# A change to a kernel

A Trainium2 kernel in raw Bass. Each change is traced through the code before it is run; then its result is given, and at the end why.

## The inputs

From the reference program:

~~~python
kernel_name = 'mk_lm_tower_d2_tok_ids256_r4_9b1fdd'
~~~

The reference program's inputs, by name, type and shape:

~~~text
x: int32 [1, 2048]
L0_tok_ple_table: float32 [32000, 512]
L0_attn_ln_gamma: float32 [64]
L0_attn_ln_beta: float32 [64]
L0_attn_in_proj_w: float32 [256, 64]
L0_attn_conv_w: float32 [128, 1, 4]
L0_attn_conv_b: float32 [128]
L0_attn_x_proj_w: float32 [36, 128]
L0_attn_dt_proj_w: float32 [128, 4]
L0_attn_dt_proj_b: float32 [128]
L0_attn_A_log: float32 [128, 16]
L0_attn_D: float32 [128]
L0_attn_out_proj_w: float32 [64, 128]
L0_attn_gate_w: float32 [64, 64]
L0_attn_gate_b: float32 [64]
L0_ffn_w1s: float32 [255, 64]
L0_ffn_b1s: float32 [255]
L0_ffn_w2s: float32 [255, 64, 64]
L0_ffn_b2s: float32 [255, 64]
L1_attn_Wq: float32 [64, 512]
L1_attn_bq: float32 [512]
L1_attn_Wk: float32 [64, 512]
L1_attn_bk: float32 [512]
L1_attn_Wv: float32 [64, 512]
L1_attn_bv: float32 [512]
L1_attn_Wu: float32 [512, 64]
L1_attn_bu: float32 [64]
L1_ffn_gate_w: float32 [64, 16]
L1_ffn_gate_b: float32 [16]
L1_ffn_w1: float32 [16, 64, 128]
L1_ffn_b1: float32 [16, 128]
L1_ffn_w2: float32 [16, 128, 64]
L1_ffn_b2: float32 [16, 64]
L1_ffn_gamma: float32 [64]
L1_ffn_beta: float32 [64]
~~~

## The kernel

This version passes the check below. Parts that the changes do not touch are left out, as marked.

~~~python
from contextlib import ExitStack
import concourse.bass as bass
from concourse import mybir
F32 = mybir.dt.float32
F32R = mybir.dt.float32r
BF16 = mybir.dt.bfloat16
I32 = mybir.dt.int32
U32 = mybir.dt.uint32
ALU = mybir.AluOpType
ACT = mybir.ActivationFunctionType
AX_X = mybir.AxisListType.X
P = 128
SEED = 1
BANK = 512
NEG = -1.0e30
class Steps:
    def __init__(self, eng, sem):
        self.eng, self.sem, self.n = eng, sem, 0
    def did(self, ins):
        ins.then_inc(self.sem, 1)
        self.n += 1
        return self.n
    def after(self, n=None):
        self.eng.wait_ge(self.sem, self.n if n is None else n)
def tower_kernel(nc, a, out):
    T = a["x"].shape[1]
    V, HID = a["L0_tok_ple_table"].shape
    E = a["L0_attn_gate_w"].shape[0]
    LAYER = 3
    NT = T // P
    NCH = T // BANK
    TPC = BANK // P
    DI = a["L0_attn_D"].shape[0]
    DS = a["L0_attn_A_log"].shape[1]
    KC = a["L0_attn_conv_w"].shape[2]
    RK = a["L0_attn_dt_proj_w"].shape[1]
    NH = a["L1_attn_Wq"].shape[1] // E
    NP = NH // 2
    NE = a["L1_ffn_gate_w"].shape[1]
    FF = a["L1_ffn_w1"].shape[2]
    ND = a["L0_ffn_w1s"].shape[0]
    NDP = ND + 1
    DL = NDP.bit_length() - 1
    NL = 2 ** (DL - 1)
    BLK = 32
    TS = -(-(T // BLK + NL) // (P // BLK * 8)) * 8
    NB = TS * (P // BLK)
    SH = BLK.bit_length() - 1
    QN = [NL >> (2 * q) for q in range(DL // 2)]
    PL = E + DL
    EPS = 1e-5
    with ExitStack() as ctx:
        def sb(name, shape, dt=F32):
            return ctx.enter_context(nc.sbuf_tensor(name, shape, dt))
        def sem(name):
            return ctx.enter_context(nc.semaphore(name))
        ps = ctx.enter_context(nc.psum_tensor("ps", [P, 8, BANK], F32))
        with nc.sbuf_tensor("arena", [P, 26 * 1024 + 64], F32) as arena:
# ... lines 59 to 70 left out
                v = v.bitcast(dt)
            if len(shape) == 2:
                return v
            names = "abcd"[:len(shape) - 1]
            return v.rearrange(f"p ({' '.join(names)}) -> p {' '.join(names)}", **dict(zip(names[1:], shape[2:])))
        ident = sb("ident", [P, P])
        nident = sb("nident", [P, P])
        identb = sb("identb", [P, P], BF16)
        mask_q = sb("mask_q", [P, P], BF16)
        mask_k = sb("mask_k", [P, P], BF16)
        sel = sb("sel", [96, 32, P], BF16)
        iota_e = sb("iota_e", [P, NE])
        iota_b = sb("iota_b", [P, 2])
        onesb = sb("onesb", [P, P], BF16)
        before = sb("before", [P, P], BF16)
# ... lines 86 to 90 left out
        xn = sb("xn", [P, NT, E])
# ... lines 92 to 96 left out
        rows = sb("rows", [P, NT], U32)
# ... lines 98 to 139 left out
        step_v = sem("vector_step")
# ... lines 141 to 146 left out
        s_ident = sem("identity_ready")
# ... lines 148 to 192 left out
        ls = part("tree", [P, NT, DL])
        pw = part("tree", [P, NT, DL])
        pay = part("tree", [P, NT, PL])
        offs = part("tree", [1, NB * len(QN)], I32)
        cnt = part("tree", [P, NL], I32)
        nbf, cumend, base, onesf = [sq[:, k * NL // E:(k + 1) * NL // E, :].rearrange("p c e -> p (c e)")
                                    for k in range(4)]
        slot = part("tree", [P, NT])
        idf2 = part("tree", [P, 2, NT])
        cnt_row = part("tree", [1, NB], I32)
        slot_i = part("tree", [P, 3, NT], I32)
# ... lines 204 to 211 left out
        rank = part("tree", [P, NT, NL])
        taken["tree"] = tw0
        ob = part("tree", [P, TS, E])
        taken["tree"] = tw0 + NT * NDP
        xsb = part("tree", [P, TS, PL])
# ... lines 217 to 220 left out
        slots_x = nc.dram_tensor("slots_x", (P * TS, PL), F32, kind="Internal").ap()
        slots_y = nc.dram_tensor("slots_y", (P * TS, E), F32, kind="Internal").ap()
# ... lines 223 to 230 left out
        s_pw = sem("tree_path_weights")
        s_pm = sem("tree_node_weights")
# ... lines 233 to 239 left out
        s_rkp = sem("ranks_in_psum")
        s_slot = sem("slots_ready")
# ... lines 242 to 244 left out
        s_pay = sem("payload_ready")
        s_scat = sem("payload_scattered")
        s_xs = sem("sorted_tokens_loaded")
        s_z = sem("z_ready")
        s_tz = sem("z_turned")
        s_zt = sem("turned_z_in_sbuf")
        s_blk = sem("tile_of_blocks_done")
        s_ob = sem("results_in_sbuf")
# ... lines 253 to 276 left out
        on = sb("on", [P, TPC, E])
# ... lines 278 to 318 left out
        HR = 8
# ... lines 320 to 354 left out
        UNITS = [(h, ic) for h in range(2) for ic in range(NCH)]
        NSTEP = sum(4 * (ic + 1) for _, ic in UNITS)
        FIRST = [sum(4 * (ic + 1) for _, ic in UNITS[:n]) for n in range(len(UNITS) + 1)]
        NU = len(UNITS)
        ns_of = lambda n: 4 * (UNITS[(n + 1) % NU][1] + 1)
        LEAD = 6
        LAG = 5
        VB = (3, 4, 6)
        step_at = lambda n, kk: kk * max(ns_of(n) - LEAD, 4) // ns_of(n)
        turn_at = lambda n: max(step_at(n, ns_of(n) - 1) + 2, 5)
        PREP = {2: {4: 0, 8: 1}, 3: {4: 2, 8: 3}}
        block = ctx.enter_context(nc.Block())
        @block.sync
        def _(sp):
            def load(dst, src, s):
                sp.dma_start(dst, src).then_inc(s, 16)
# ... lines 371 to 382 left out
            ):
                load(dst, src, s_wm)
            sp.wait_ge(s_zero, 1)
            for t0 in range(0, TS, TS // 4):
                load(slots_x.rearrange("(p t) d -> p t d", t=TS)[:, t0:t0 + TS // 4, :],
                     zeros[:, :].rearrange("p (t d) -> p t d", d=PL), s_zf)
            sp.wait_ge(s_wpad, 1)
            row = lambda ap: ap.rearrange("(o n) -> o n", o=1)
            m = "L1_attn_"
# ... lines 392 to 407 left out
            ):
                load(dst, src, s_we)
            sp.wait_ge(s_tpad, 1)
            m = "L0_ffn_"
            for dst, src in (
# ... lines 413 to 417 left out
            for q, n in enumerate(QN):
                load(w2q[q][0:E, :].rearrange("p (n o) -> p n o", o=E),
                     a[m + "w2s"][n - 1:2 * n - 1].rearrange("n d o -> d n o"), s_w2n)
                for h in range(2):
                    load(w2q[q][E:P, :].rearrange("p (n h o) -> p n h o", h=2, o=E)[:, :, h, :],
                         a[m + "w2s"][n // 2 - 1:n - 1].rearrange("n d o -> d n o"), s_w2n)
            sp.wait_ge(s_scat, NT * 16)
            load(xsb[:, :, :], slots_x.rearrange("(p t) d -> p t d", t=TS), s_xs)
            sp.wait_ge(s_ob, TS // 2 + SEED)
            load(slots_y.rearrange("(p t) d -> p t d", t=TS), ob[:, :, :], s_obs)
            sp.wait_ge(s_fin, 1)
            sp.dma_start(out.rearrange("b (c p) d -> p (b c) d", p=P), xn[:, :, :]).then_inc(s_out, 16)
            sp.wait_ge(s_out, 16)
        N_WM, N_WA, N_WE, N_WT, N_W2 = 13 * 16, 8 * 16, 9 * 16, 5 * 16, 3 * (DL // 2) * 16
        @block.gpsimd
        def _(pool):
# ... lines 434 to 436 left out
            pool.affine_select(out=ident[:, :], in_=ident[:, :], compare_op=ALU.not_equal, fill=1.0,
                               base=0, pattern=[[-1, P]], channel_multiplier=1).then_inc(s_ident, 1)
            pool.wait_ge(s_ident, 1)
            for t in (wqk[E:P], wv[E:P], gw[E:P], b2[:, :]):
                st.did(pool.memset(t, 0.0))
# ... lines 442 to 517 left out
            def weights(h, slot):
                pool.tensor_copy(wh[:, slot, :, :], wqk[:, :, h * E:(h + 1) * E]).then_inc(s_qs, 1)
                pool.tensor_copy(wuh[:, slot, :], wu[:, h, :]).then_inc(s_qs, 1)
            def head_values(h, slot):
                pool.tensor_copy(vh[:, slot, :, 0:E], vall[:, :, h * E:(h + 1) * E]).then_inc(s_vh, 1)
# ... lines 523 to 558 left out
        def _(pe):
            for s in (s_op, s_mt, s_av, s_pj, s_blk, s_tz, s_m2, s_ytp):
                pe.sem_inc(s, SEED)
            def turn_tokens(k):
                pe.wait_ge(s_xn, k + 1)
                for c in range(NT):
                    last = pe.transpose(ps[0:E, c // TPC, (c % TPC) * P:(c % TPC + 1) * P], xn[:, c, :], ident[:, :])
                    if c % TPC == TPC - 1:
                        last.then_inc(s_xtp, 1)
# ... lines 568 to 607 left out
            with pe.Fori(0, NCH) as c:
                for s in range(DS):
                    mv = bc[:, bass.ds(c * BANK, BANK)]
                    pe.wait_ge(s_dbu, (c * DS + s - 1 if s >= 2 else c * DS) + SEED)
                    pe.matmul(ps[:, s % 2, :], sel[:, s, :], mv, start=True, stop=True).then_inc(s_bb, 1)
                    pe.wait_ge(s_hc, (c * DS + s - 1 if s >= 2 else c * DS) + SEED)
                    pe.matmul(ps[:, 2 + s % 2, :], sel[:, DS + s, :], mv, start=True, stop=True).then_inc(s_cb, 1)
                pe.wait_ge(s_y, c + 1 + SEED)
                pe.matmul(ps[0:E, bass.ds(4 + c, 1), :].rearrange("p o n -> p (o n)"), woT[:, :], yb[:, 1, :],
                          start=True, stop=True).then_inc(s_op, 1)
            for c in range(NCH):
# ... lines 619 to 621 left out
                for r in range(TPC):
                    last = pe.transpose(ps[:, c % 2, r * E:(r + 1) * E], mo[:, c % 2, r * P:(r + 1) * P], ident[0:E, 0:E])
                last.then_inc(s_mt, 1)
            turn_tokens(1)
            pe.wait_ge(s_wt, N_WT)
# ... lines 627 to 635 left out
            pe.wait_ge(s_sce, NT // 2)
            pe.matmul(ps[:, 6, 0:NL], onesb[:, :], pre[:, NT - 1, :], start=True, stop=True).then_inc(s_cnt, 1)
            for c in range(NT):
                dst = ps[:, c // TPC, (c % TPC) * NL:(c % TPC + 1) * NL]
                m = pe.matmul(dst, before[:, :], ohb[:, c, :], start=True, stop=c == 0)
                if c:
                    m = pe.matmul(dst, onesb[:, :], pre[:, c - 1, :], start=False, stop=True)
            m.then_inc(s_rkp, 1)
            pe.wait_ge(s_lc, 1)
            for k in range(2):
                m = pe.matmul(ps[0:1, 7, k * P:(k + 1) * P], nbf[:, k:k + 1], ident[:, :], start=True, stop=True)
# ... lines 647 to 649 left out
            pe.wait_ge(s_sce, NT // 2)
            pe.wait_ge(s_pm, 1)
            for k in range(2):
                for c in range(NT):
# ... lines 654 to 660 left out
                    m = pe.matmul(ps[:, 4 + c // 8, (c % 8) * E:(c % 8 + 1) * E], pmT[:, k, c * P:(c + 1) * P],
                                  b2n[:, k, :], start=(k == 0), stop=(k == 1))
            m.then_inc(s_sum, 1)
            pe.wait_ge(s_w2n, N_W2)
            BT, NQ = P // BLK, len(QN)
            place = [pe.alloc_register(f"place{i}") for i in range(BT * NQ)]
            with pe.Fori(0, TS // 8) as it:
                for v in range(9):
                    if v < 8:
                        pe.wait_ge(s_zt, (it * 8 + v - 1 if v >= 2 else it * 8) + SEED)
                        pe.wait_ge(s_z, it * 8 + v + 1)
                        for q in range(NQ):
                            m = pe.matmul(ps[:, v % 2, q * P:(q + 1) * P],
                                          zz[:, v % 2, 2 * q:2 * q + 2, :].rearrange("p k e -> p (k e)"),
                                          ident[:, :], start=True, stop=True)
                        m.then_inc(s_tz, 1)
                    if v >= 1:
                        w = v - 1
                        pe.load(place, offs[0:1, bass.ds(it * (8 * BT * NQ) + w * BT * NQ, BT * NQ)])
                        if w % 2 == 0:
                            pe.wait_ge(s_ob, (it * 4 + w // 2 - 1 if w >= 4 else it * 4) + SEED)
                        pe.wait_ge(s_zt, it * 8 + w + 1 + SEED)
                        for b in range(BT):
                            for q in range(NQ):
                                o = pe.snap(place[b * NQ + q], min_val=0, max_val=(QN[q] - 1) * E)
                                m = pe.matmul(ps[0:BLK, 2 + (w // 2) % 2, ((w % 2) * BT + b) * E:((w % 2) * BT + b + 1) * E],
                                              zt[:, w % 2, q, b * BLK:(b + 1) * BLK], w2q[q][:, bass.ds(o, E)],
                                              start=(q == 0), stop=(q == NQ - 1))
                        m.then_inc(s_blk, 1)
            turn_tokens(2)
            pe.wait_ge(s_xt, 3 * NCH)
            pe.wait_ge(s_wa, N_WA)
            def prep(u, slot, c):
                pe.wait_ge(s_ql, u + SEED)
                pe.matmul(ps[:, 5, :], wh[:, slot, :, :].rearrange("p t e -> p (t e)"), xt[:, c * BANK:(c + 1) * BANK],
                          start=True, stop=True).then_inc(s_qkp, 1)
            def scores_max(p, n, k):
# ... lines 698 to 705 left out
                if g >= 3:
                    pe.wait_ge(s_mxd, p * NSTEP + g - (1 if g in (4, 5) else 2) + SEED)
                m = pe.matmul(ps[:, g % 3, 0:w], q1[:, h, q0:q0 + P], k1[:, h, jc * BANK:jc * BANK + w],
                              start=True, stop=jc < ic)
# ... lines 710 to 712 left out
            def turn_max(p, n):
                pe.wait_ge(s_mx4, p * NU + n + 1 + SEED)
                if n >= 1:
                    pe.wait_ge(s_hd, p * NU + n - 1 + SEED)
                for r in range(TPC):
                    m = pe.matmul(ps[0:2, 7, r * P:(r + 1) * P], mhl[:, n % 2, r, :], nident_r[:, :],
                                  start=True, stop=True)
                m.then_inc(s_mrp, 1)
            def scores_turned(p, n, k):
# ... lines 722 to 724 left out
                bank = 3 + g % 2
                pe.wait_ge(s_ex, (p * NSTEP + g - 1 if g >= 2 else p * NSTEP) + SEED)
                qs = slice(ic * BANK + lo, (ic + 1) * BANK)
                pe.matmul(ps[:, bank, lo:BANK], k1[:, h, k * P:(k + 1) * P], q1[:, h, qs], start=True, stop=False)
# ... lines 729 to 733 left out
            def values(p, n, k):
                h, ic = UNITS[n]
                g = FIRST[n] + k
                lo = max(0, k - 4 * ic) * P
                if k == 0:
                    pe.wait_ge(s_ot, p * NU + n + SEED)
                    if ic == 0:
                        pe.wait_ge(s_vh, p * 2 + h + 1)
                pe.wait_ge(s_ex, p * NSTEP + g + 1 + SEED)
                m = pe.matmul(ps[0:E + 1, 6, lo:BANK], vh[:, h, k, :], pt[g % 4][:, lo:BANK],
                              start=(k == 0), stop=(k == 4 * ic + 3))
                m.then_inc(s_av, 1)
            def project(p, n):
                pe.wait_ge(s_ot, p * NU + n + 1 + SEED)
                pe.wait_ge(s_hd, p * NU + n + SEED)
                for r in range(TPC):
                    m = pe.matmul(ps[:, 7, r * (E + 1):(r + 1) * (E + 1)], ot[:, r * P:(r + 1) * P],
                                  wuh[:, UNITS[n][0], :], start=True, stop=True)
                m.then_inc(s_pj, 1)
# ... lines 753 to 817 left out
            def up(c, e, first):
                g = c * NE + e
                if e >= 2 or not first:
                    pe.wait_ge(s_rl, g - 1 + SEED)
                for k in range(2):
                    m = pe.matmul(ps[:, e % 2, :], w1p[:, k, e * FF:(e + 1) * FF], x1[:, bass.ds(c * BANK, BANK)],
                                  start=(k == 0), stop=(k == 1))
                m.then_inc(s_m1, 1)
                if e >= 2 or not first:
                    pe.wait_ge(s_hg, g - 1 + SEED)
                pe.matmul(ps[:, 2 + e % 2, :], sel[:, e, :], bc[:, bass.ds(c * BANK, BANK)],
                          start=True, stop=True).then_inc(s_gb, 1)
            def down(c, w):
                if w % 2:
                    pe.wait_ge(s_hlp, c * (NE // 2) + w // 2 + 1)
                else:
                    pe.wait_ge(s_hld, c * (NE // 2) + w // 2 + 1)
                for k in range(2):
                    m = pe.matmul(ps[:, 4, :], w2p[:, w, :, :].rearrange("p k e -> p (k e)"), hp[:, k, w % HR, :],
                                  start=False, stop=(w == NE - 1 and k == 1))
                m.then_inc(s_m2, 1)
            def finish(c):
                pe.wait_ge(s_yt, c + 1 + SEED)
                pe.wait_ge(s_ya, c + SEED)
                for r in range(TPC):
                    m = pe.matmul(ps[:, 5, r * E:(r + 1) * E], yt[:, r * P:(r + 1) * P], ident2[:, :],
                                  start=True, stop=True)
                m.then_inc(s_ytp, 1)
            def chunk(c, before, first):
                for e in range(NE):
                    up(c, e, first)
                    if e == LAG:
                        pe.wait_ge(s_yt, c + SEED)
                        pe.matmul(ps[:, 4, :], b2[:, :], gT[:, bass.ds(c * BANK, BANK)], start=True, stop=False)
                    if e >= LAG:
                        down(c, e - LAG)
                    elif not first:
                        down(before, NE - LAG + e)
                    if e == LAG + 1 and not first:
                        finish(before)
# ... lines 858 to 861 left out
                down(NCH - 1, w)
            finish(NCH - 1)
        @block.scalar
        def _(act):
            for s in (s_zt, s_ex, s_ot, s_yt):
                act.sem_inc(s, SEED)
            def ln_std(k):
                act.wait_ge(s_var, k + 1)
                act.activation(stat[:, 3, :], stat[:, 2, :], ACT.Sqrt).then_inc(s_std, 1)
            def turned(k):
                for c in range(NCH):
                    act.wait_ge(s_xtp, k * NCH + c + 1)
                    act.activation(xt[0:E, c * BANK:(c + 1) * BANK], ps[0:E, c, :], ACT.Copy).then_inc(s_xt, 1)
            act.wait_ge(s_wm, N_WM)
            act.activation(neg_a[:, :], alog[:, :], ACT.Exp).then_inc(step_s, 1)
            act.wait_ge(step_s, 1)
            act.mul(neg_a[:, :], neg_a[:, :], -1.0).then_inc(step_s, 1)
            act.wait_ge(s_pad, 1)
            act.wait_ge(s_wps, 1)
            for dst, src in (
# ... lines 882 to 885 left out
            ):
                last = act.activation(dst, src, ACT.Copy)
            last.then_inc(s_wsb, 1)
            act.wait_ge(s_wdp, 1)
            act.activation(wdelta[:, :], ps[:, 6, 0:DI], ACT.Copy).then_inc(s_wds, 1)
# ... lines 891 to 906 left out
            for c in range(NCH):
                act.wait_ge(s_dlp, c + 1)
                act.activation(spl[:, c, :], ps[:, 6 + c % 2, :], ACT.Abs, bias=dtb[:, :]).then_inc(s_abs, 1)
            for c in range(NCH):
                act.wait_ge(s_abs, c + 1)
                act.activation(spl[:, c, :], spl[:, c, :], ACT.Exp, scale=-1.0).then_inc(step_s, 1)
            for c in range(NCH):
                act.wait_ge(step_s, 3 + c)
                act.activation(spl[:, c, :], spl[:, c, :], ACT.Ln, bias=1.0).then_inc(s_ln1, 1)
            act.wait_ge(s_zf, 4 * 16)
            with act.Fori(0, NCH) as c:
                for s in range(DS):
                    if s == 0:
                        act.wait_ge(s_dcur, c + 1)
                    act.wait_ge(s_scan, (c * DS + s - 1 if s >= 2 else c * DS) + SEED)
                    act.activation(dA[:, s % 2, :], dcur[:, :], ACT.Exp,
                                   scale=neg_a[:, s:s + 1]).then_inc(s_da, 1)
# ... lines 924 to 926 left out
            turned(1)
            for b in range(NT // 2):
                act.wait_ge(s_sc, 2 * b + 2)
                act.activation(sc[:, 2 * b:2 * b + 2, 0:ND],
                               ps[:, (4 + b) % 8, :].rearrange("p (c n) -> p c n", n=NDP)[:, :, 0:ND], ACT.Copy)\
                   .then_inc(s_sce, 1)
            act.wait_ge(s_ls, 1)
            act.activation(ls[:, :, :], ls[:, :, :], ACT.Abs).then_inc(s_pw, 1)
            act.wait_ge(s_pw, 1)
            act.activation(pw[:, :, :], ls[:, :, :], ACT.Gelu).then_inc(s_pw, 1)
            for b in range(8):
                act.wait_ge(s_pmp, b + 1)
                act.activation(pmT[:, b // 4, (b % 4) * BANK:(b % 4 + 1) * BANK], ps[:, b, :], ACT.Copy)\
                   .then_inc(s_pmT, 1)
            act.wait_ge(s_sum, 1)
            with act.Fori(0, TS // 8) as it:
                for v in range(8):
                    act.wait_ge(s_tz, it * 8 + v + 1 + SEED)
                    act.wait_ge(s_blk, (it * 8 + v - 1 if v >= 2 else it * 8) + SEED)
                    act.activation(zt[:, v % 2, :, :].rearrange("p q s -> p (q s)"), ps[:, v % 2, :], ACT.Copy)\
                       .then_inc(s_zt, 1)
            ln_std(3)
            turned(2)
            def hi_parts(u, slot, c):
                cs = slice(c * BANK, (c + 1) * BANK)
                act.wait_ge(s_qkp, u + 1)
                act.activation(q1[0:E, slot, cs], ps[0:E, 5, :], ACT.Copy, scale=float(E) ** -0.5)
                act.activation(k1[0:E, slot, cs], ps[E:P, 5, :], ACT.Copy).then_inc(s_qh, 1)
            for c in range(NCH):
                hi_parts(c, 0, c)
                for t in range(c * TPC, (c + 1) * TPC):
                    act.wait_ge(s_vp, t + 1)
                    act.activation(vall[:, t, :], ps[:, VB[t % 3], :], ACT.Copy).then_inc(s_va, 1)
            def pair(p, last):
                for n, (h, ic) in enumerate(UNITS):
                    for k in range(4 * (ic + 1)):
# ... lines 963 to 967 left out
                        act.wait_ge(s_st, p * NSTEP + g + 1)
                        act.wait_ge(s_av, (p * NSTEP + g - 3 if g >= 4 else p * NSTEP) + SEED)
                        act.activation(pt[g % 4][:, lo:BANK], ps[:, 3 + g % 2, lo:BANK], ACT.Exp).then_inc(s_ex, 1)
                    act.wait_ge(s_av, p * NSTEP + FIRST[n + 1] + SEED)
                    act.wait_ge(s_pj, p * NU + n + SEED)
# ... lines 973 to 986 left out
            act.wait_ge(s_d, 1)
            act.activation(tw[:, 1, :], tw[:, 0, :], ACT.Exp).then_inc(s_e, 1)
            act.wait_ge(s_gp0, 1)
            for c in range(NCH):
# ... lines 991 to 994 left out
            def hidden_hi(c, w, first):
                act.wait_ge(s_hg, c * NE + w + 1 + SEED)
                if w >= HR or not first:
                    act.wait_ge(s_m2, c * NE + w - HR + 1 + SEED)
                act.activation(hp[:, 0, w % HR, :], hg[:, w % 4, :], ACT.Copy).then_inc(s_hh, 1)
            def summed(c):
                act.wait_ge(s_m2, c * NE + NE + SEED)
                act.wait_ge(s_ytp, c + SEED)
                act.activation(yt[:, :], ps[:, 4, :], ACT.Copy).then_inc(s_yt, 1)
            def chunk(c, before, first):
                for e in range(NE):
                    act.wait_ge(s_m1, c * NE + e + 1)
                    if e >= 2 or not first:
                        act.wait_ge(s_hg, c * NE + e - 1 + SEED)
                    act.activation(hr[:, e % 2, :], ps[:, e % 2, :], ACT.Relu, bias=b1T[:, e:e + 1]).then_inc(s_rl, 1)
                    if e >= 1:
                        hidden_hi(c, e - 1, first)
                    elif not first:
                        hidden_hi(before, NE - 1, False)
                    if e == LAG and not first:
                        summed(before)
# ... lines 1016 to 1022 left out
        def _(dve):
# ... lines 1024 to 1027 left out
            def wide(col):
                return col.unsqueeze(2).to_broadcast([P, NT, E])
            def layernorm(src, dst, k):
                st.after()
                st.did(dve.tensor_reduce(stat[:, 0, :], src, AX_X, ALU.add))
                st.after()
                st.did(dve.tensor_scalar(stat[:, 0, :], stat[:, 0, :], -1.0 / E, None, ALU.mult))
                st.after()
                st.did(dve.tensor_tensor(cen[:, :, :], src, wide(stat[:, 0, :]), ALU.add))
                st.after()
                st.did(dve.tensor_tensor(sq[:, :, :], cen[:, :, :], cen[:, :, :], ALU.mult))
                st.after()
                st.did(dve.tensor_reduce(stat[:, 1, :], sq[:, :, :], AX_X, ALU.add))
                st.after()
                dve.tensor_scalar(stat[:, 2, :], stat[:, 1, :], 1.0 / E, EPS, ALU.mult, ALU.add).then_inc(s_var, 1)
                dve.wait_ge(s_std, k + 1)
                st.did(dve.reciprocal(stat[:, 4, :], stat[:, 3, :]))
                st.after()
                st.did(dve.tensor_tensor(dst, cen[:, :, :], wide(stat[:, 4, :]), ALU.mult))
# ... lines 1047 to 1093 left out
            for c in range(NCH):
# ... lines 1095 to 1098 left out
                dve.wait_ge(s_u, c + 1)
                dve.tensor_tensor(du[:, cs], delta[:, cs], u[:, cs], ALU.mult).then_inc(s_dl, 1)
            dve.wait_ge(s_dl, NCH)
            dve.wait_ge(s_zg, NCH + 1)
            n0 = st.n
            with dve.Fori(0, NCH) as c:
                cd = bass.ds(c * BANK, BANK)
                dve.tensor_copy(dcur[:, :], delta[:, cd]).then_inc(s_dcur, 1)
                for s in range(DS + 1):
                    if s < DS:
                        dve.wait_ge(s_bb, c * DS + s + 1)
                        dve.tensor_tensor(dbu[:, s % 2, :], du[:, cd], ps[:, s % 2, :], ALU.mult).then_inc(s_dbu, 1)
                    if s >= 1:
                        dve.wait_ge(s_cb, c * DS + s)
                        dve.wait_ge(s_scan, c * DS + s + SEED)
                        dve.wait_ge(s_yac, c * (DS - 1) + (max(1, s - 5) if s >= 5 else 0) + SEED)
                        dve.tensor_tensor(hc[:, (s - 1) % 4, :], hs[:, s - 1, 1:BANK + 1], ps[:, 2 + (s - 1) % 2, :],
                                          ALU.mult).then_inc(s_hc, 1)
                    if s < DS:
                        dve.wait_ge(s_da, c * DS + s + 1)
# ... lines 1119 to 1121 left out
                        dve.tensor_tensor_scan(hs[:, s, 1:BANK + 1], dA[:, s % 2, :], dbu[:, s % 2, :],
                                               hs[:, s, 0:1], ALU.mult, ALU.add).then_inc(s_scan, 1)
                dve.wait_ge(s_hc, c * DS + DS + SEED)
                dve.tensor_copy(hs[:, :, 0:1], hs[:, :, BANK:BANK + 1]).then_inc(s_h1, 1)
# ... lines 1126 to 1129 left out
                dve.wait_ge(s_op, c + SEED)
                dve.tensor_tensor(yb[:, 1, :], yb[:, 0, :], sz[:, cd], ALU.mult).then_inc(s_y, 1)
            st.n = n0 + NCH
            for c in range(NCH + 1):
# ... lines 1134 to 1142 left out
                    dve.tensor_tensor(hv, hv, ps[:, (c - 1) % 2, 0:TPC * E].rearrange("p (r e) -> p r e", e=E), ALU.add)\
                       .then_inc(s_h1, 1)
            dve.wait_ge(s_h1, 2 * NCH + SEED)
            layernorm(h1[:, :, :], xn[:, :, :], 2)
            st.after()
            dve.sem_inc(s_xn, 1)
            st.did(dve.memset(mk[:, :, 0:1], 1.0))
            st.did(dve.memset(mk[:, :, ND:NDP], 0.0))
            dve.wait_ge(s_sce, NT // 2)
            st.did(dve.memset(sc[:, :, ND:NDP], 0.0))
            for i in range(DL - 1):
                lo, n = 2 ** i - 1, 2 ** i
                kids = mk[:, :, 2 * lo + 1:2 * lo + 1 + 2 * n].rearrange("p c (n h) -> p c n h", h=2)
# ... lines 1156 to 1171 left out
            st.after()
            for i in range(DL):
                lo, n = 2 ** i - 1, 2 ** i
                st.did(dve.tensor_reduce(ls[:, :, DL - 1 - i:DL - i].rearrange("p c o -> p (c o)"), sc[:, :, lo:lo + n],
                                         AX_X, ALU.add))
            st.after()
            dve.sem_inc(s_ls, 1)
            st.did(dve.memset(onesf[:, :], 1.0))
            dve.wait_ge(s_cnt, 1)
            st.did(dve.tensor_scalar(cnt[:, :], ps[:, 6, 0:NL], float(BLK - 1), None, ALU.add))
            st.after()
            st.did(dve.tensor_scalar(cnt[:, :], cnt[:, :], SH, None, ALU.logical_shift_right))
            st.after()
            st.did(dve.tensor_copy(nbf[:, :], cnt[:, :]))
            st.after()
            st.did(dve.tensor_tensor_scan(cumend[:, :], onesf[:, :], nbf[:, :], 0.0, ALU.mult, ALU.add))
            st.after()
            st.did(dve.tensor_tensor(base[:, :], cumend[:, :], nbf[:, :], ALU.subtract))
            st.after()
            st.did(dve.tensor_scalar(base[:, :], base[:, :], float(BLK), None, ALU.mult))
            dve.wait_ge(s_const, 1)
            for k in range(2):
                st.after()
                st.did(dve.tensor_scalar(onesf[:, :], cumend[:, :], iota_b[:, k:k + 1], None, ALU.is_le))
                st.after()
                st.did(dve.tensor_reduce(nbf[:, k:k + 1], onesf[:, :], AX_X, ALU.add))
            st.after()
            dve.tensor_scalar(nbf[:, 0:2], nbf[:, 0:2], float(NL - 1), None, ALU.min).then_inc(s_lc, 1)
            dve.wait_ge(s_rkp, 1)
            for c in range(NCH):
                st.did(dve.tensor_tensor(rank[:, c * TPC:(c + 1) * TPC, :], ps[:, c, :].rearrange("p (r n) -> p r n", n=NL),
                                         base[:, :].unsqueeze(1).to_broadcast([P, TPC, NL]), ALU.add))
            st.after()
            st.did(dve.tensor_tensor(rank[:, :, :], rank[:, :, :], leaf, ALU.mult))
            st.after()
# ... lines 1207 to 1215 left out
            st.after()
            st.did(dve.scalar_tensor_tensor(slot[:, :], idf2[:, 1, :], float(TS), idf2[:, 0, :], ALU.mult, ALU.add))
            st.after()
            st.did(dve.tensor_copy(rows[:, :], slot[:, :]))
            st.after()
            dve.sem_inc(s_slot, 1)
            dve.wait_ge(s_lr, 1)
            st.did(dve.tensor_copy(cnt_row, ps[0:1, 7, 0:NB]))
            offq = offs[:, :].rearrange("p (b q) -> p b q", q=len(QN))
            for q in range(len(QN)):
                st.after()
                st.did(dve.tensor_scalar(offq[:, :, q], cnt_row, 2 * q, E.bit_length() - 1,
                                         ALU.logical_shift_right, ALU.logical_shift_left))
            st.after()
            dve.sem_inc(s_offs, 1)
            dve.wait_ge(s_pw, 2)
            for i in range(DL):
                lo, n = 2 ** i - 1, 2 ** i
                st.did(dve.tensor_tensor(sc[:, :, lo:lo + n], mk[:, :, lo:lo + n],
                                         pw[:, :, DL - 1 - i:DL - i].to_broadcast([P, NT, n]), ALU.mult))
            st.after()
            dve.sem_inc(s_pm, 1)
            st.did(dve.tensor_copy(pay[:, :, 0:E], xn[:, :, :]))
            st.did(dve.tensor_copy(pay[:, :, E:PL], pw[:, :, :]))
            st.after()
            dve.sem_inc(s_pay, 1)
            dve.wait_ge(s_sum, 1)
            for k in range(2):
                hv = h1[:, 8 * k:8 * k + 8, :]
                st.did(dve.tensor_tensor(hv, hv, ps[:, 4 + k, :].rearrange("p (r e) -> p r e", e=E), ALU.add))
            dve.wait_ge(s_xs, 16)
            with dve.Fori(0, TS // 8) as it:
                for v in range(10):
                    if v < 8:
                        dve.wait_ge(s_tz, (it * 8 + v - 1 if v >= 2 else it * 8) + SEED)
                        xv = xsb[:, bass.ds(it * 8 + v, 1), :]
                        dve.tensor_tensor(zz[:, v % 2, :, :], xv[:, :, 0:E].to_broadcast([P, DL, E]),
                                          xv[:, :, E:PL].rearrange("p o k -> p (o k)").unsqueeze(2).to_broadcast([P, DL, E]),
                                          ALU.mult).then_inc(s_z, 1)
                    if v % 2 == 1 and v >= 3:
                        w = (v - 3) // 2
                        dve.wait_ge(s_blk, it * 8 + 2 * w + 2 + SEED)
                        pv = ps[0:BLK, 2 + w % 2, :].rearrange("p (t b e) -> p t b e", t=2, e=E)
                        for b in range(P // BLK):
                            last = dve.tensor_copy(ob[b * BLK:(b + 1) * BLK, bass.ds(it * 8 + 2 * w, 2), :], pv[:, :, b, :])
                        last.then_inc(s_ob, 1)
            dve.wait_ge(s_res, NT * 16)
            st.did(dve.tensor_tensor(h1[:, :, :], h1[:, :, :], res[:, :, :], ALU.add))
            st.after()
            dve.sem_inc(s_h2, 1)
            layernorm(h1[:, :, :], xn[:, :, :], 3)
# ... lines 1267 to 1271 left out
            def lo_parts(u, slot, c):
                cs = slice(c * BANK, (c + 1) * BANK)
                dve.wait_ge(s_qh, u + 1)
                dve.scalar_tensor_tensor(q1[E:P, slot, cs], ps[0:E, 5, :], float(E) ** -0.5,
                                         q1[0:E, slot, cs].bitcast(F32), ALU.mult, ALU.subtract)
                dve.tensor_tensor(k2[0:E, slot, cs], ps[E:P, 5, :], k1[0:E, slot, cs].bitcast(F32), ALU.subtract)\
                   .then_inc(s_ql, 1)
            def take_max(p, n, at=None):
                h, ic = UNITS[n % NU]
                ns = 4 * (ic + 1)
                for k in range(ns):
# ... lines 1283 to 1287 left out
                    dve.wait_ge(s_sm, p * NSTEP + g + 1)
                    dve.tensor_reduce(mx[:, n % 2, r, jc:jc + 1], ps[:, g % 3, 0:w], AX_X, ALU.max).then_inc(s_mxd, 1)
                dve.wait_ge(s_mxd, p * NSTEP + n // NU * NSTEP + FIRST[n % NU] + ns + SEED)
                u = p * NU + n
                dve.tensor_reduce(mx4[:, n % 2, :], mx[:, n % 2, :, 0:ic + 1], AX_X, ALU.max).then_inc(s_mh, 1)
                dve.wait_ge(s_mh, 2 * u + 1)
                dve.tensor_copy(mhl[:, n % 2, :, 0], mx4[:, n % 2, :]).then_inc(s_mh, 1)
# ... lines 1295 to 1297 left out
            def max_row(p, n):
                h, ic = UNITS[n % NU]
                cs = slice(ic * BANK, (ic + 1) * BANK)
                dve.wait_ge(s_mrp, p * NU + n + 1)
                dve.tensor_copy(q2[E:E + 2, h, cs], ps[0:2, 7, :]).then_inc(s_mr, 1)
# ... lines 1303 to 1413 left out
            def hidden_lo(c, w, first):
                dve.wait_ge(s_hh, c * NE + w + 1 + SEED)
                if w >= HR or not first:
                    dve.wait_ge(s_m2, c * NE + w - HR + 1 + SEED)
                dve.tensor_tensor(hp[:, 1, w % HR, :], hg[:, w % 4, :], hp[:, 0, w % HR, :].bitcast(F32),
                                  ALU.subtract).then_inc(s_hld, 1)
            def add_chunk(c):
                dve.wait_ge(s_ytp, c + 1 + SEED)
                xv = xn[:, bass.ds(c * TPC, TPC), :]
                dve.tensor_tensor(xv, xv, ps[:, 5, 0:TPC * E].rearrange("p (r e) -> p r e", e=E), ALU.add)\
                   .then_inc(s_ya, 1)
# ... lines 1425 to 1451 left out
_INS = ['x', 'L0_tok_ple_table', 'L0_attn_ln_gamma', 'L0_attn_ln_beta', 'L0_attn_in_proj_w', 'L0_attn_conv_w',
# ... lines 1453 to 1457 left out
def kernel(**inputs):
# ... lines 1459 to 1464 left out
    for name in _INS:
        v = _np.ascontiguousarray(inputs[name])
        arrays[f"in_{name}"] = v
        args[name] = nc.dram_tensor(f"in_{name}", v.shape, _mybir.dt.from_np(v.dtype), kind="ExternalInput").ap()
    t = inputs["x"].shape[1]
    d = inputs["L0_attn_gate_w"].shape[0]
    out = nc.dram_tensor("out_h", (1, t, d), _mybir.dt.float32, kind="ExternalOutput").ap()
# ... lines 1472 to 1475 left out
~~~

## The check

Each version is built for the chip and then run in the instruction-level simulator with its race detector on. The run must end, and the outputs must be finite and agree with the reference within bounds. A version can fail by a data race, a semaphore race, a deadlock, NaN or inf, wrong values, a read of memory that it has not written, or a refusal by the build. The simulator fills memory that was never written with NaN and refuses most reads of bytes that still belong to an earlier tile.

## Change 1, to the kernel above

~~~diff
--- before.py
+++ after.py
@@ -43,7 +43,8 @@
     DL = NDP.bit_length() - 1
     NL = 2 ** (DL - 1)
     BLK = 32
-    TS = -(-(T // BLK + NL) // (P // BLK * 8)) * 8
+    UT = 16
+    TS = -(-(T // BLK + NL) // (P // BLK * UT)) * UT
     NB = TS * (P // BLK)
     SH = BLK.bit_length() - 1
     QN = [NL >> (2 * q) for q in range(DL // 2)]
@@ -74,6 +75,7 @@
             names = "abcd"[:len(shape) - 1]
             return v.rearrange(f"p ({' '.join(names)}) -> p {' '.join(names)}", **dict(zip(names[1:], shape[2:])))
         ident = sb("ident", [P, P])
+        spare = sb("spare", [P, 8])
         nident = sb("nident", [P, P])
         identb = sb("identb", [P, P], BF16)
         mask_q = sb("mask_q", [P, P], BF16)
@@ -422,6 +424,7 @@
                     load(w2q[q][E:P, :].rearrange("p (n h o) -> p n h o", h=2, o=E)[:, :, h, :],
                          a[m + "w2s"][n // 2 - 1:n - 1].rearrange("n d o -> d n o"), s_w2n)
             sp.wait_ge(s_scat, NT * 16)
+            sp.wait_ge(s_pm, 1)
             load(xsb[:, :, :], slots_x.rearrange("(p t) d -> p t d", t=TS), s_xs)
             sp.wait_ge(s_ob, TS // 2 + SEED)
             load(slots_y.rearrange("(p t) d -> p t d", t=TS), ob[:, :, :], s_obs)
@@ -664,11 +667,11 @@
             pe.wait_ge(s_w2n, N_W2)
             BT, NQ = P // BLK, len(QN)
             place = [pe.alloc_register(f"place{i}") for i in range(BT * NQ)]
-            with pe.Fori(0, TS // 8) as it:
-                for v in range(9):
-                    if v < 8:
-                        pe.wait_ge(s_zt, (it * 8 + v - 1 if v >= 2 else it * 8) + SEED)
-                        pe.wait_ge(s_z, it * 8 + v + 1)
+            with pe.Fori(0, TS // UT) as it:
+                for v in range(UT + 1):
+                    if v < UT:
+                        pe.wait_ge(s_zt, (it * UT + v - 1 if v >= 2 else it * UT) + SEED)
+                        pe.wait_ge(s_z, it * UT + v + 1)
                         for q in range(NQ):
                             m = pe.matmul(ps[:, v % 2, q * P:(q + 1) * P],
                                           zz[:, v % 2, 2 * q:2 * q + 2, :].rearrange("p k e -> p (k e)"),
@@ -676,10 +679,10 @@
                         m.then_inc(s_tz, 1)
                     if v >= 1:
                         w = v - 1
-                        pe.load(place, offs[0:1, bass.ds(it * (8 * BT * NQ) + w * BT * NQ, BT * NQ)])
+                        pe.load(place, offs[0:1, bass.ds(it * (UT * BT * NQ) + w * BT * NQ, BT * NQ)])
                         if w % 2 == 0:
-                            pe.wait_ge(s_ob, (it * 4 + w // 2 - 1 if w >= 4 else it * 4) + SEED)
-                        pe.wait_ge(s_zt, it * 8 + w + 1 + SEED)
+                            pe.wait_ge(s_ob, (it * (UT // 2) + w // 2 - 1 if w >= 4 else it * (UT // 2)) + SEED)
+                        pe.wait_ge(s_zt, it * UT + w + 1 + SEED)
                         for b in range(BT):
                             for q in range(NQ):
                                 o = pe.snap(place[b * NQ + q], min_val=0, max_val=(QN[q] - 1) * E)
@@ -865,13 +868,17 @@
         def _(act):
             for s in (s_zt, s_ex, s_ot, s_yt):
                 act.sem_inc(s, SEED)
+            def table(func, k):
+                act.activation(spare[:, k:k + 1], ident[:, 0:1], func)
             def ln_std(k):
+                table(ACT.Sqrt, k)
                 act.wait_ge(s_var, k + 1)
                 act.activation(stat[:, 3, :], stat[:, 2, :], ACT.Sqrt).then_inc(s_std, 1)
             def turned(k):
                 for c in range(NCH):
                     act.wait_ge(s_xtp, k * NCH + c + 1)
                     act.activation(xt[0:E, c * BANK:(c + 1) * BANK], ps[0:E, c, :], ACT.Copy).then_inc(s_xt, 1)
+            act.wait_ge(s_ident, 1)
             act.wait_ge(s_wm, N_WM)
             act.activation(neg_a[:, :], alog[:, :], ACT.Exp).then_inc(step_s, 1)
             act.wait_ge(step_s, 1)
@@ -930,23 +937,23 @@
                 act.activation(sc[:, 2 * b:2 * b + 2, 0:ND],
                                ps[:, (4 + b) % 8, :].rearrange("p (c n) -> p c n", n=NDP)[:, :, 0:ND], ACT.Copy)\
                    .then_inc(s_sce, 1)
+            table(ACT.Gelu, 6)
             act.wait_ge(s_ls, 1)
-            act.activation(ls[:, :, :], ls[:, :, :], ACT.Abs).then_inc(s_pw, 1)
-            act.wait_ge(s_pw, 1)
             act.activation(pw[:, :, :], ls[:, :, :], ACT.Gelu).then_inc(s_pw, 1)
             for b in range(8):
                 act.wait_ge(s_pmp, b + 1)
                 act.activation(pmT[:, b // 4, (b % 4) * BANK:(b % 4 + 1) * BANK], ps[:, b, :], ACT.Copy)\
                    .then_inc(s_pmT, 1)
             act.wait_ge(s_sum, 1)
-            with act.Fori(0, TS // 8) as it:
-                for v in range(8):
-                    act.wait_ge(s_tz, it * 8 + v + 1 + SEED)
-                    act.wait_ge(s_blk, (it * 8 + v - 1 if v >= 2 else it * 8) + SEED)
+            with act.Fori(0, TS // UT) as it:
+                for v in range(UT):
+                    act.wait_ge(s_tz, it * UT + v + 1 + SEED)
+                    act.wait_ge(s_blk, (it * UT + v - 1 if v >= 2 else it * UT) + SEED)
                     act.activation(zt[:, v % 2, :, :].rearrange("p q s -> p (q s)"), ps[:, v % 2, :], ACT.Copy)\
                        .then_inc(s_zt, 1)
             ln_std(3)
             turned(2)
+            table(ACT.Exp, 7)
             def hi_parts(u, slot, c):
                 cs = slice(c * BANK, (c + 1) * BANK)
                 act.wait_ge(s_qkp, u + 1)
@@ -1146,6 +1153,7 @@
             layernorm(h1[:, :, :], xn[:, :, :], 2)
             st.after()
             dve.sem_inc(s_xn, 1)
+            st.did(dve.tensor_copy(pay[:, :, 0:E], xn[:, :, :]))
             st.did(dve.memset(mk[:, :, 0:1], 1.0))
             st.did(dve.memset(mk[:, :, ND:NDP], 0.0))
             dve.wait_ge(s_sce, NT // 2)
@@ -1175,6 +1183,8 @@
                 st.did(dve.tensor_reduce(ls[:, :, DL - 1 - i:DL - i].rearrange("p c o -> p (c o)"), sc[:, :, lo:lo + n],
                                          AX_X, ALU.add))
             st.after()
+            st.did(dve.scalar_tensor_tensor(ls[:, :, :], ls[:, :, :], -1.0, ls[:, :, :], ALU.mult, ALU.max))
+            st.after()
             dve.sem_inc(s_ls, 1)
             st.did(dve.memset(onesf[:, :], 1.0))
             dve.wait_ge(s_cnt, 1)
@@ -1189,6 +1199,33 @@
             st.did(dve.tensor_tensor(base[:, :], cumend[:, :], nbf[:, :], ALU.subtract))
             st.after()
             st.did(dve.tensor_scalar(base[:, :], base[:, :], float(BLK), None, ALU.mult))
+            dve.wait_ge(s_rkp, 1)
+            st.after()
+            for c in range(NCH):
+                st.did(dve.tensor_tensor(rank[:, c * TPC:(c + 1) * TPC, :], ps[:, c, :].rearrange("p (r n) -> p r n", n=NL),
+                                         base[:, :].unsqueeze(1).to_broadcast([P, TPC, NL]), ALU.add))
+            st.after()
+            st.did(dve.tensor_tensor(rank[:, :, :], rank[:, :, :], leaf, ALU.mult))
+            st.after()
+            st.did(dve.tensor_reduce(slot[:, :], rank[:, :, :], AX_X, ALU.add))
+            st.after()
+            st.did(dve.tensor_copy(slot_i[:, 0, :], slot[:, :]))
+            st.after()
+            st.did(dve.tensor_scalar(slot_i[:, 1, :], slot_i[:, 0, :], P.bit_length() - 1, None, ALU.logical_shift_right))
+            st.did(dve.tensor_scalar(slot_i[:, 2, :], slot_i[:, 0, :], P - 1, None, ALU.bitwise_and))
+            st.after()
+            st.did(dve.tensor_copy(idf2[:, 0, :], slot_i[:, 1, :]))
+            st.did(dve.tensor_copy(idf2[:, 1, :], slot_i[:, 2, :]))
+            st.after()
+            st.did(dve.scalar_tensor_tensor(slot[:, :], idf2[:, 1, :], float(TS), idf2[:, 0, :], ALU.mult, ALU.add))
+            st.after()
+            st.did(dve.tensor_copy(rows[:, :], slot[:, :]))
+            st.after()
+            dve.sem_inc(s_slot, 1)
+            dve.wait_ge(s_pw, 1)
+            st.did(dve.tensor_copy(pay[:, :, E:PL], pw[:, :, :]))
+            st.after()
+            dve.sem_inc(s_pay, 1)
             dve.wait_ge(s_const, 1)
             for k in range(2):
                 st.after()
@@ -1197,28 +1234,6 @@
                 st.did(dve.tensor_reduce(nbf[:, k:k + 1], onesf[:, :], AX_X, ALU.add))
             st.after()
             dve.tensor_scalar(nbf[:, 0:2], nbf[:, 0:2], float(NL - 1), None, ALU.min).then_inc(s_lc, 1)
-            dve.wait_ge(s_rkp, 1)
-            for c in range(NCH):
-                st.did(dve.tensor_tensor(rank[:, c * TPC:(c + 1) * TPC, :], ps[:, c, :].rearrange("p (r n) -> p r n", n=NL),
-                                         base[:, :].unsqueeze(1).to_broadcast([P, TPC, NL]), ALU.add))
-            st.after()
-            st.did(dve.tensor_tensor(rank[:, :, :], rank[:, :, :], leaf, ALU.mult))
-            st.after()
-            st.did(dve.tensor_reduce(slot[:, :], rank[:, :, :], AX_X, ALU.add))
-            st.after()
-            st.did(dve.tensor_copy(slot_i[:, 0, :], slot[:, :]))
-            st.after()
-            st.did(dve.tensor_scalar(slot_i[:, 1, :], slot_i[:, 0, :], P.bit_length() - 1, None, ALU.logical_shift_right))
-            st.did(dve.tensor_scalar(slot_i[:, 2, :], slot_i[:, 0, :], P - 1, None, ALU.bitwise_and))
-            st.after()
-            st.did(dve.tensor_copy(idf2[:, 0, :], slot_i[:, 1, :]))
-            st.did(dve.tensor_copy(idf2[:, 1, :], slot_i[:, 2, :]))
-            st.after()
-            st.did(dve.scalar_tensor_tensor(slot[:, :], idf2[:, 1, :], float(TS), idf2[:, 0, :], ALU.mult, ALU.add))
-            st.after()
-            st.did(dve.tensor_copy(rows[:, :], slot[:, :]))
-            st.after()
-            dve.sem_inc(s_slot, 1)
             dve.wait_ge(s_lr, 1)
             st.did(dve.tensor_copy(cnt_row, ps[0:1, 7, 0:NB]))
             offq = offs[:, :].rearrange("p (b q) -> p b q", q=len(QN))
@@ -1228,36 +1243,31 @@
                                          ALU.logical_shift_right, ALU.logical_shift_left))
             st.after()
             dve.sem_inc(s_offs, 1)
-            dve.wait_ge(s_pw, 2)
             for i in range(DL):
                 lo, n = 2 ** i - 1, 2 ** i
                 st.did(dve.tensor_tensor(sc[:, :, lo:lo + n], mk[:, :, lo:lo + n],
                                          pw[:, :, DL - 1 - i:DL - i].to_broadcast([P, NT, n]), ALU.mult))
             st.after()
             dve.sem_inc(s_pm, 1)
-            st.did(dve.tensor_copy(pay[:, :, 0:E], xn[:, :, :]))
-            st.did(dve.tensor_copy(pay[:, :, E:PL], pw[:, :, :]))
-            st.after()
-            dve.sem_inc(s_pay, 1)
             dve.wait_ge(s_sum, 1)
             for k in range(2):
                 hv = h1[:, 8 * k:8 * k + 8, :]
                 st.did(dve.tensor_tensor(hv, hv, ps[:, 4 + k, :].rearrange("p (r e) -> p r e", e=E), ALU.add))
             dve.wait_ge(s_xs, 16)
-            with dve.Fori(0, TS // 8) as it:
-                for v in range(10):
-                    if v < 8:
-                        dve.wait_ge(s_tz, (it * 8 + v - 1 if v >= 2 else it * 8) + SEED)
-                        xv = xsb[:, bass.ds(it * 8 + v, 1), :]
+            with dve.Fori(0, TS // UT) as it:
+                for v in range(UT + 2):
+                    if v < UT:
+                        dve.wait_ge(s_tz, (it * UT + v - 1 if v >= 2 else it * UT) + SEED)
+                        xv = xsb[:, bass.ds(it * UT + v, 1), :]
                         dve.tensor_tensor(zz[:, v % 2, :, :], xv[:, :, 0:E].to_broadcast([P, DL, E]),
                                           xv[:, :, E:PL].rearrange("p o k -> p (o k)").unsqueeze(2).to_broadcast([P, DL, E]),
                                           ALU.mult).then_inc(s_z, 1)
                     if v % 2 == 1 and v >= 3:
                         w = (v - 3) // 2
-                        dve.wait_ge(s_blk, it * 8 + 2 * w + 2 + SEED)
+                        dve.wait_ge(s_blk, it * UT + 2 * w + 2 + SEED)
                         pv = ps[0:BLK, 2 + w % 2, :].rearrange("p (t b e) -> p t b e", t=2, e=E)
                         for b in range(P // BLK):
-                            last = dve.tensor_copy(ob[b * BLK:(b + 1) * BLK, bass.ds(it * 8 + 2 * w, 2), :], pv[:, :, b, :])
+                            last = dve.tensor_copy(ob[b * BLK:(b + 1) * BLK, bass.ds(it * UT + 2 * w, 2), :], pv[:, :, b, :])
                         last.then_inc(s_ob, 1)
             dve.wait_ge(s_res, NT * 16)
             st.did(dve.tensor_tensor(h1[:, :, :], h1[:, :, :], res[:, :, :], ALU.add))
~~~

### Trace

1. The diff, in order.
 - Constants: `UT = 16` replaces the 8 in `TS`.
 - New SBUF tensor `spare` [P, 8].
 - SP: `sp.wait_ge(s_pm, 1)` before the `xsb` load.
 - PE: the tree loop unrolls by UT (banks 0-3; s_zt, s_z, s_tz, s_ob, s_blk; `offs` index).
 - ACT: `table` writes `spare`, called in `ln_std`, before Gelu and before the attention head; a wait on `s_ident`; the Abs and its `s_pw` increment go; the zt loop unrolls by UT.
 - DVE: the copy `pay[:, :, 0:E]` moves to just after layernorm 2; an absolute value on `ls`; the rank/slot block moves ahead of the `nbf` loop; the `pw` part of `pay` and `s_pay` move after `s_slot`; the wait on `s_pw` goes from 2 to 1; the zz/ob loop unrolls by UT.

2. Shapes. The eight `pmT` copies use `b % 4` with BANK columns, so NCH = 4, T = 2048, NT = 16. A rank bank holds TPC = 4 groups of NL, which fits NL = 128, giving DL = 8, NDP = 256. `wqk[E:P]` together with the w2q halves gives E = 64. Old TS: ceil(192/32)*8 = 48. New: ceil(192/64)*16 = 48. TS is unchanged, so NB = 192, the DRAM shapes and the zero fill (TS // 4 = 12) stay. The loop makes 48 // 16 = 3 trips with no remainder.

3. Unrolled loop, first trip (it = 0). DVE v = 0 and 1 wait s_tz >= 1, met by the SEED; v = 2 waits 0 + 1 + 1 = 2, which is the first turn, the reader of `zz[:, 0]`. PE v = 2 waits s_zt >= 2, so ACT has emptied bank 0. ACT v = 2 waits s_blk >= 2, so block 0 has finished with `zt[:, 0]`. PE w = 4 uses bank 2 + 2 % 2 = 2 and waits s_ob >= 0 + 2 - 1 + 1 = 2, so pair 0 has left bank 2. These agree.

4. Middle and last trips. At it = 1, w = 0, PE waits s_ob >= 8 + 1: eight pairs per trip. DVE makes its pairs at odd v from 3 to 17, w = 0..7, which is eight. At v = 17 it waits s_blk >= it*16 + 14 + 2 + 1 = it*16 + 17, meaning all 16 blocks. At it = 2, w = 15, the `offs` index is 2*256 + 240 = 752, length 16, end 768 = NB * 4. The last `ob` index is 32 + 14, length 2, end 48. SP waits 24 + 1, the total. Could the loop stall? DVE at v = 3 wants block 1; PE emits it at v = 2 after turn 2, which needs s_z >= 3, already given at DVE v = 2. There is no cycle, and larger v repeats this.

5. PE registers: 16 `place` registers, allocated outside the loop as before; only the number of snaps in the body doubles. Nothing printed sets a limit for those, so no fault is derived from it.

6. `spare` and `table`. Who writes `ident` before ACT reads it? Pool's `affine_select(...).then_inc(s_ident, 1)`; ACT's `act.wait_ge(s_ident, 1)` stands before all calls. Pool's wait follows its own increment, and ACT's SEED increments precede its wait, so no printed line makes Pool depend on ACT there. The inputs are 0 or 1: Sqrt, Gelu and Exp are finite. Columns k, 6 and 7 are distinct for the printed calls (`ln_std(3)`, 6, 7), and nothing reads `spare`. Both operands are SBUF fp32 [P, 1], legal for ScalarE. Growth is 32 bytes per partition, too small for a sum.

7. Abs moved to DVE. `scalar_tensor_tensor(ls, ls, -1.0, ls, mult, max)` gives max(-x, x) = |x|. Its two SBUF inputs start at the same partition, so the Trainium skill's page on VectorE, which warns of a hang when two inputs start in different quadrants, does not apply. Input and output are the same elements in the same pattern. The reductions before it are closed by `st.after()`, and another `st.after()` stands before `dve.sem_inc(s_ls, 1)`. ACT then reads `ls` and writes `pw`.

8. `s_pw`. The removed block held `act.wait_ge(s_pw, 1)` and one increment; the total falls from 2 to 1. The one DVE wait on 2 is removed and replaced by `dve.wait_ge(s_pw, 1)`, standing earlier than both `pay[:, :, E:PL]` and the `sc` products. A wait for 2 in a left-out line would hang, but none is printed. With one increment by one instruction, no semaphore ambiguity arises.

9. Rank block moved. Does `s_rkp` need `s_lc`, which is now raised later? PE issues the rank matmuls and `m.then_inc(s_rkp, 1)` before `pe.wait_ge(s_lc, 1)`. No cycle. DVE's `base` write is followed by `dve.wait_ge(s_rkp, 1)` and `st.after()`. `base` is a separate quarter of `sq` from `nbf`, `onesf` and `cumend`, so the later `nbf` loop neither needs nor disturbs the ranks. Each dependent pair in the block has `st.after()`, needed because the DRAIN alone does not make a read after write safe on VectorE, as the VectorE page of the Trainium skill states.

10. PSUM around it. DVE reads banks 0-3 after s_rkp. PE's following writes go to bank 7 after s_lc, which now comes after these reads. The later `pm` work waits on `s_pm`, also after them. ACT's bank reads of the scores ended by s_sce. No two engines meet in a bank.

11. `pay` early. The copy of `xn` follows layernorm 2 and `st.after()`, so `xn` is complete; PE only reads `xn` at that time. `pay` lies in the arena. Could a mamba buffer under it still be in use? `dve.wait_ge(s_h1, 2 * NCH + SEED)` precedes layernorm 2, and the h1 additions consume the turned `mo`, the end of that stage. The body of `part` and the map of the arena are partly left out, so the exact overlap is not visible; the `mk` memsets stand right beside the copy without a further wait.

12. `s_pay` and the DMA. Both halves of `pay` are closed: the first by many later `st.after()` calls, the second by the `st.after()` before `sem_inc(s_pay)`. `rows` is closed before `s_slot`. Pool's scatter lines are left out; an earlier `s_pay` only frees them sooner.

13. The `xsb` hazard. `xsb` starts at `tw0 + NT * NDP` = 4096 words past tw0 and takes 48*72 = 3456 words over earlier tree buffers. Previously `s_scat` implied `s_pay`, hence `s_pm`. Now the scatter can finish while DVE still reads `mk` in the `sc` products. Is the load held? `sp.wait_ge(s_pm, 1)` holds it, and `s_pm` is raised after `st.after()`, so those reads have finished. `rank` is read before `s_slot`. PE reads `sc` after `s_pm`, exactly as far from the load as before; `ob`, at tw0, is written only after DVE's `s_sum` wait. Could SP waiting on `s_pm` deadlock? `s_pm` needs `s_lr` from PE, and the loads PE needs (`s_wt`, `s_w2n`) are issued earlier on SP. No cycle.

14. `offs` for `pe.load`: `s_offs` is raised before `s_pm`, and PE waits `s_pm` ahead of the tree loop. Order kept.

15. Weighing. No printed line yields a fault. The riskiest new access is the `xsb` load after an earlier scatter, closed by `sp.wait_ge(s_pm, 1)`; next is the early `pay` write, held behind the `s_h1` wait. The remaining doubt lies in the unseen arena map and Pool lines. The forecast is a pass.

Verdict before the run: it passes the check (chance of passing: 88 in 100).

### Result

The version passed the check.

## Why change 1 passed

A near version failed with a data race:

~~~text
RaceCondition: Single-core race (core 0)
WRITE(arena) without proper synchronization with prior op READ(arena) which is DVE instruction #370, but this WRITE is only synchronized with DVE instructions through #359. The current op is SDMA packets on HWDGE queue of SP (qSPDynamicHW) engines 0,1,2,3,4,5,6,7,8,9,10,11,12,13,14,15 (#52 on engine 0).
Prior Instruction I-8016 : DVE TensorTensor out=[dt.float32@arena_set+13984:[[26688, 128], [256, 16]]] in=[dt.float32@arena_set+18080:[[26688, 128], [256, 16]], dt.float32@arena_set+11527:[[26688, 128], [8, 16]]] op=AluOpType.mult  update:S[vector_step]++1
[cut]
~~~

From that version to this one:

~~~diff
--- before.py
+++ after.py
@@ -425,4 +425,5 @@
                          a[m + "w2s"][n // 2 - 1:n - 1].rearrange("n d o -> d n o"), s_w2n)
             sp.wait_ge(s_scat, NT * 16)
+            sp.wait_ge(s_pm, 1)
             load(xsb[:, :, :], slots_x.rearrange("(p t) d -> p t d", t=TS), s_xs)
             sp.wait_ge(s_ob, TS // 2 + SEED)
~~~

The place most likely to break is `xsb`. It starts at `tw0 + NT * NDP`, where `mk` also sits: the message's read at `arena_set+18080` is 16*256 = 4096 words past the `sc` output at +13984. The load fills 48*72 = 3456 of the 4096 words of `mk`.

In the kernel before the change, `s_pay` was raised after `dve.sem_inc(s_pm, 1)`. A wait for the full scatter therefore also covered the products that read `mk`. Change 1 raises `s_pay` before those products, so `sp.wait_ge(s_scat, NT * 16)` no longer covers them.

The passing version adds `sp.wait_ge(s_pm, 1)`, and `s_pm` follows a closing `st.after()`. The near version lacks only that line. Its message names the pair: an SP DMA write, ordered with DVE only through #359, against the DVE multiply #370. That multiply is the first product, i = 0: its `pw` operand at +11527 has stride 8 over 16 tokens.

The deciding rule comes from the code and the message: overlaid arena bytes that another engine reads may be rewritten only after a wait that covers the last of those reads. The Trainium skill's DMA page agrees that semaphore waits sit on the issuing sequencer, so SP is the right place for this one.

The unroll keeps TS at 48 and its counts close.

On a chip. No chip run of this version is shown, and a pass in the simulator leaves that open.

The trace in hindsight. The forecast was right. Step 13 decided it: it saw that an early `s_pay` frees the scatter, and closed the `mk` read with `sp.wait_ge(s_pm, 1)`.

Step 13 is false in "exactly as far from the load as before": the `pay` copies and the scatter used to stand between `s_pm` and the load and no longer must. It does no harm, since `sc` spans +13984 to +18080, where `xsb` begins.

Step 5 is false in "only the number of snaps in the body doubles": `pe.load` calls go from 8 to 16, and the waits and matmuls double too. Step 9 is false in "a separate quarter of `sq`": each piece takes NL // E = 2 of the NT = 16 rows, an eighth of `sq`. The four pieces are still disjoint, so its conclusion stands.

Steps 11, 12 and part of 13 (the loads behind `s_wt`) rested on left-out lines. The pass settles, for the simulator, the early `pay` write, the Pool scatter and the deadlock doubt.

To carry over. When a change raises a semaphore earlier, list every wait downstream that relied on it for buffers it did not name, above all loads into overlaid memory. Check that each lost order has its own wait.
